# A change to a kernel

A Trainium2 kernel in raw Bass. Each change is traced through the code before it is run; then its result is given, and at the end why.

## The inputs

From the reference program:

~~~python
kernel_name = 'mk_perceiver_d2_seqx_r2_81bd69'
~~~

The reference program's inputs, by name, type and shape:

~~~text
x: float32 [4, 128, 512]
ctx_1024: float32 [4, 2048, 512]
mask_BxS2_bk0: bool [4, 2048]
L0_xattn_Wq: float32 [512, 512]
L0_xattn_bq: float32 [512]
L0_xattn_Wk: float32 [512, 512]
L0_xattn_bk: float32 [512]
L0_xattn_Wv: float32 [512, 512]
L0_xattn_bv: float32 [512]
L0_xattn_Wo: float32 [512, 512]
L0_xattn_bo: float32 [512]
L0_attn_mask: bool [1024, 1024]
L0_attn_Wq: float32 [512, 512]
L0_attn_bq: float32 [512]
L0_attn_Wk: float32 [512, 512]
L0_attn_bk: float32 [512]
L0_attn_Wv: float32 [512, 512]
L0_attn_bv: float32 [512]
L0_attn_Wo: float32 [512, 512]
L0_attn_bo: float32 [512]
L0_ffn_clip_x: float32 [1]
L0_ffn_clip_down: float32 [1]
L0_ffn_w_gate: float32 [1408, 512]
L0_ffn_w_up: float32 [1408, 512]
L0_ffn_w_down: float32 [512, 1408]
L1_xattn_ln_x_g: float32 [512]
L1_xattn_ln_x_b: float32 [512]
L1_xattn_ln_l_g: float32 [512]
L1_xattn_ln_l_b: float32 [512]
L1_xattn_Wq: float32 [512, 1024]
L1_xattn_Wkv: float32 [512, 2048]
L1_xattn_Wout: float32 [1024, 512]
L1_xattn_ln_o_g: float32 [512]
L1_xattn_ln_o_b: float32 [512]
L1_attn_W_qkv: float32 [1536, 512]
L1_attn_b_qkv: float32 [1536]
L1_ffn_w1: float32 [512, 2048]
L1_ffn_b1: float32 [2048]
L1_ffn_w2: float32 [2048, 512]
L1_ffn_b2: float32 [512]
~~~

## The kernel

This version passes the check below. Parts that the changes do not touch are left out, as marked.

~~~python
from contextlib import ExitStack
import concourse.bass as bass
from concourse import mybir
P = 128
B = 4
D = 512
KT = D // P
SKV = 2048
CH = 512
NCH = B * SKV // CH
H = 16
F0 = 1408
# ... lines 13 to 15 left out
BANK = 512
EPS = 1e-5
X_SCALE = 16.0
W_SCALE = 64.0
UNSCALE = 1.0 / (X_SCALE * W_SCALE)
# ... lines 21 to 35 left out
def before_last(c, n):
    return c + n < NCH if isinstance(c, int) else True
def batch_of(c):
    return c // (SKV // CH)
# ... lines 40 to 44 left out
    def sem(self, name):
        SPENT.append(self.nc.alloc_semaphore(f"{self.prefix}_{name}"))
        return SPENT[-1]
# ... lines 48 to 52 left out
def layer_norm(nc, g, name, src, z, zT=None, affine=None, loads=()):
    with ExitStack() as ctx:
# ... lines 55 to 60 left out
        with nc.Block() as block:
# ... lines 62 to 65 left out
            def _(dve):
# ... lines 67 to 76 left out
                for b in range(B):
                    nc.vector.tensor_scalar(z[:, b, :], src[:, b, :], mv[:, b, 0:1], rstd[:, b:b + 1],
                                            ALU.subtract, ALU.mult).then_inc(z_done, 1)
# ... lines 80 to 89 left out
            def _(act):
                act.wait_ge(var_done, 1)
                nc.scalar.activation(std[:], veps[:], ACT.Sqrt).then_inc(std_done, 1)
                if zT is not None:
                    for k in (0, 1):
# ... lines 95 to 97 left out
                        else:
                            nc.scalar.activation(zT[:, k, :], g.PS[:, k, :], ACT.Identity,
                                                 bias=affine[1][:, k:k + 1], scale=affine[0][:, k:k + 1])\
# ... lines 101 to 112 left out
    for dst, src, sem in loads:
# ... lines 114 to 136 left out
def add_product(nc, g, name, a, w, bias, loaded):
    with ExitStack() as ctx:
# ... lines 139 to 142 left out
        with nc.Block() as block:
# ... lines 144 to 164 left out
            def _(dve):
# ... lines 166 to 169 left out
                for b in range(B):
                    nc.vector.tensor_tensor(g.x[:, b, :], g.x[:, b, :], bias[:], ALU.add).then_inc(based, 1)
                dve.wait_ge(based, B)
                for b in range(B):
                    dve.wait_ge(product, b + 1)
                    nc.vector.tensor_tensor(g.x[:, b, :], g.PS[:, 4 + b, :], g.x[:, b, :], ALU.add)\
                        .then_inc(added, 1)
def context_attention_0(nc, g, d):
    DH, HG, W = D // H, 4, 33
    UNITS = 8
# ... lines 180 to 187 stand in the diff
        acc = m.sb("acc", [P, B, H, W])
        wk_hi, wk_lo = m.sb("wk_hi", [P, KT * D], F16), m.sb("wk_lo", [P, KT * D], F16)
        wv_hi, wv_lo = m.sb("wv_hi", [P, KT * D], F16), m.sb("wv_lo", [P, KT * D], F16)
        wk = [w[:].rearrange("p (k n) -> p k n", k=KT) for w in (wk_hi, wk_lo)]
        wv = [w[:].rearrange("p (k n) -> p k n", k=KT) for w in (wv_hi, wv_lo)]
        cf = [m.sb(f"cf{i}", [P, KT * CH]) for i in range(2)]
        loaded_c = [m.sem("loaded_c0"), m.sem("loaded_c1")]
        qs_in = m.sem("qs_in")
        with ExitStack() as sub:
# ... lines 197 to 206 left out
            layer_norm(nc, g, "a0ln", g.x, z, zT,
# ... lines 208 to 210 left out
                       + [(cf[e][:], d["ctxT"][e], loaded_c[e]) for e in range(2)])
# ... lines 212 to 215 left out
            with nc.Block() as block:
# ... lines 217 to 248 left out
                def _(act):
                    for i, hi in enumerate((wk_hi, wv_hi)):
                        act.wait_ge(w_in[i], 16)
                        nc.scalar.activation(hi[:], w_raw[:, i, :], ACT.Copy, scale=W_SCALE).then_inc(w_hi_done, 1)
                    act.wait_ge(scaled, 1)
                    for f in range(KT):
                        act.wait_ge(product, f + 1)
                        nc.scalar.activation(qf[:, f, :], g.PS[:, f, :], ACT.Identity, bias=bqs[:, f:f + 1],
                                             scale=DH ** -0.5).then_inc(q_done, 1)
# ... lines 258 to 262 left out
                def _(dve):
                    dve.wait_ge(loaded, 48)
                    nc.vector.tensor_scalar(bqs[:], bq[:], DH ** -0.5, None, ALU.mult).then_inc(scaled, 1)
                    for i, (hi, lo) in enumerate(((wk_hi, wk_lo), (wv_hi, wv_lo))):
                        dve.wait_ge(w_hi_done, i + 1)
                        nc.vector.scalar_tensor_tensor(out=lo[:], in0=w_raw[:, i, :], scalar=W_SCALE, in1=hi[:],
                                                       op0=ALU.mult, op1=ALU.subtract).then_inc(w_lo_done, 1)
                    for f in range(KT):
                        dve.wait_ge(hi_done, f + 1)
                        nc.vector.tensor_tensor(q_lo[:, f, :], qf[:, f, :], q_hi[:, f, :], ALU.subtract)\
# ... lines 273 to 276 left out
                    nc.vector.tensor_tensor(cq_lo[:], cq[:], cq_hi[:], ALU.subtract).then_inc(cq_lo_done, 1)
        with ExitStack() as sub:
            s = Memory(nc, sub, "a0c")
            c_hi = [s.sb(f"c_hi{i}", [P, KT, CH], F16) for i in range(2)]
            c_lo = [s.sb(f"c_lo{i}", [P, KT, CH], F16) for i in range(2)]
            k_hi, k_lo = s.sb("k_hi", [P, KT, CH], F16), s.sb("k_lo", [P, KT, CH], F16)
            ks = [s.sb(f"ks{i}", [P, HG, KT, CH], F16) for i in range(2)]
            v_hi = [s.sb(f"v_hi{i}", [P, CH // P, H, W], F16) for i in range(2)]
            v_lo = [s.sb(f"v_lo{i}", [P, CH // P, H, W], F16) for i in range(2)]
# ... lines 286 to 307 stand in the diff
            def bank_pair(u):
                s0 = S0 + 2 * (u % 2)
                return g.PS[:, s0:s0 + 2, :].rearrange("p a n -> p (a n)")
            with nc.Block() as block:
                @block.sync
                def _(sp):
                    def stack_keys(c):
                        e = c % 2
                        if c >= 2:
                            sp.wait_ge(scores, UNITS * (c - 1))
# ... lines 318 to 327 left out
                    for c in range(1, NCH):
                        if c + 1 < NCH:
                            sp.wait_ge(c_lo_done, KT * c)
                            sp.dma_start(cf[(c + 1) % 2][:], d["ctxT"][c + 1]).then_inc(loaded_c[(c + 1) % 2], 16)
                        stack_keys(c)
                @block.gpsimd
                def _(pool):
                    def context_hi(c, k):
                        e = c % 2
# ... lines 337 to 356 stand in the diff
                    pool.wait_ge(ones_set, 4)
                    for e in range(2):
                        nc.gpsimd.memset(ks[e][3 * DH:ROWS, :, :, :], 1.0).then_inc(ones_set, 1)
# ... lines 360 to 372 stand in the diff
                        act.wait_ge(k_product, KT * c + f + 1)
                        if c >= 1:
                            act.wait_ge(ks_in[(c - 1) % 2], 16 * COPIES * ((c - 1) // 2 + 1))
                        nc.scalar.activation(k_hi[:, f, :], g.PS[:, J0 + f % 2, :], ACT.Copy, scale=UNSCALE)\
                            .then_inc(k_hi_done, 1)
                    def value_hi(c, t):
                        act.wait_ge(v_product, 4 * c + t + 1)
                        if c >= 2:
                            act.wait_ge(outputs, UNITS * (c - 1))
                        nc.scalar.activation(v_hi[c % 2][:, t, :, 0:DH], g.PS[:, J0 + t % 2, :], ACT.Copy,
                                             scale=UNSCALE).then_inc(v_hi_done, 1)
                    def evacuate(c, n):
# ... lines 385 to 402 stand in the diff
                    nc.scalar.preload_act_table_set(LN_EXP_SET)
                    for n in range(8):
                        evacuate(0, n)
                    for c in range(NCH):
                        for u in range(UNITS):
                            if c + 1 < NCH and u >= 1:
                                evacuate(c + 1, u - 1)
                            below_zero(c, u)
                        if c + 1 < NCH:
# ... lines 412 to 423 stand in the diff
                            nc.vector.scalar_tensor_tensor(out=k_lo[:, n, :], in0=g.PS[:, J0 + n % 2, :],
                                                           scalar=UNSCALE, in1=k_hi[:, n, :], op0=ALU.mult,
                                                           op1=ALU.subtract).then_inc(k_lo_done, 1)
                        else:
                            t = n - 4
                            dve.wait_ge(v_hi_done, 4 * c + t + 1)
                            nc.vector.scalar_tensor_tensor(
# ... lines 431 to 468 stand in the diff
                                split_lo(c + 1, u - 1)
                            if before(c, u, 2):
# ... lines 471 to 478 stand in the diff
                    p_low(NCH - 1, UNITS - 2)
                    p_low(NCH - 1, UNITS - 1)
                    accumulate(NCH - 1)
                @block.tensor
                def _(pe):
                    def project(c, n):
                        e = c % 2
                        if n == 0:
                            pe.wait_ge(c_lo_done, KT * (c + 1))
# ... lines 488 to 496 left out
                        for i, j in ((0, 0), (0, 1), (1, 0)):
                            for k in range(KT):
                                x = (c_hi, c_lo)[j][e]
# ... lines 500 to 508 left out
                    def score(c, u):
# ... lines 510 to 512 left out
                        if before(c, u, 2):
                            pe.wait_ge(p_done, UNITS * c + u - 1)
# ... lines 515 to 517 left out
                            mm = nc.tensor.matmul(g.PS[:, S0 + 2 * (u % 2) + i // HG, j * P:(j + 1) * P],
                                                  ks[e][0:ROWS, j, f, t * P:(t + 1) * P],
                                                  qs[0:ROWS, j, f, b * P:(b + 1) * P], start=True, stop=True)
                        mm.then_inc(scores, 1)
                    def output(c, u):
                        e, t, half = c % 2, u // 2, u % 2
                        if u == 0:
# ... lines 525 to 531 stand in the diff
                                mm = nc.tensor.matmul(out, p[:, u % 4, h * P:(h + 1) * P],
                                                      v[e][:, t, 8 * half + h, :],
                                                      start=(u < 2 and h == 0 and step == 0),
                                                      stop=(u >= 6 and h == 7 and step == 2),
                                                      skip_group_check=True)
                        mm.then_inc(outputs, 1)
                    LAG = 3
# ... lines 539 to 541 left out
                    for c in range(NCH):
                        for u in range(UNITS):
                            score(c, u)
                            if c + 1 < NCH:
                                project(c + 1, u)
                            if before(c, u, LAG):
                                output(*before(c, u, LAG))
                    for u in range(UNITS - LAG, UNITS):
                        output(NCH - 1, u)
# ... lines 551 to 575 left out
def linear_attention_0(nc, g, d):
    DH, HG, W = D // H, 4, 33
    with ExitStack() as ctx:
# ... lines 579 to 582 left out
        with ExitStack() as sub:
# ... lines 584 to 586 left out
            bias, bv = s.sb("bias", [P, 2, KT]), s.sb("bv", [P, D])
            ex, pos = s.sb("ex", [P, 2 * KT, D]), s.sb("pos", [P, 2 * KT, D])
            w_in = [s.sem(f"w_in{i}") for i in range(3)]
            product, neg_done, exp_done, pos_done, phi_done = s.sem("product"), s.sem("neg_done"), s.sem("exp_done"), s.sem("pos_done"), s.sem("phi_done")
# ... lines 591 to 593 left out
            layer_norm(nc, g, "l0ln", g.x, z, zT,
                       loads=[weights(0, "L0a_wqT"), (bias[:, 0, :], d["L0a_bq"], w_in[0]),
                              weights(1, "L0a_wkT"), (bias[:, 1, :], d["L0a_bk"], w_in[1]),
                              weights(2, "L0a_wvT"), (bv[:], d["L0a_bv"].broadcast_to([P, D]), w_in[2])])
            with nc.Block() as block:
# ... lines 599 to 622 left out
                def _(act):
                    for n in range(2 * KT):
                        act.wait_ge(neg_done, n + 1)
                        nc.scalar.activation(ex[:, n, :], ex[:, n, :], ACT.Exp).then_inc(exp_done, 1)
                @block.vector
                def _(dve):
                    def both_signs(n):
                        y_bias = bias[:, n // KT, n % KT:n % KT + 1]
                        dve.wait_ge(product, n + 1)
                        dve.wait_ge(w_in[n // KT], 32)
                        nc.vector.tensor_scalar(ex[:, n, :], g.PS[:, n, :], y_bias, 0.0, ALU.add, ALU.min)\
                            .then_inc(neg_done, 1)
# ... lines 635 to 661 left out
        with ExitStack() as sub:
# ... lines 663 to 665 left out
            tri_in, scores, masked = s.sem("tri_in"), s.sem("scores"), s.sem("masked")
# ... lines 667 to 669 left out
            with nc.Block() as block:
# ... lines 671 to 676 left out
                def _(pe):
                    def score(n):
# ... lines 679 to 681 left out
                        nc.tensor.matmul(g.PS[:, n % 4, :], k[:, f, b * P:(b + 1) * P], q[:, b, f, :],
                                         start=True, stop=True).then_inc(scores, 1)
# ... lines 684 to 700 left out
                def _(dve):
# ... lines 702 to 716 left out
                    for n in range(B * KT):
                        dve.wait_ge(scores, n + 1)
# ... lines 719 to 728 left out
def quantised_weights(nc, g, d, raw, loaded, q, scales, loads):
    with ExitStack() as ctx:
# ... lines 731 to 737 left out
        before = {"w_gate": 0, "w_up": FT0, "w_down": 2 * FT0}
        with nc.Block() as block:
            @block.sync
            def _(sp):
                sp.wait_ge(int_done, before["w_up"])
# ... lines 743 to 762 left out
            def _(pool):
                for j, name in enumerate(names):
# ... lines 765 to 767 left out
                    for i in range(n):
                        pool.wait_ge(shifted, before[name] + i + 1)
# ... lines 770 to 785 left out
            def _(pe):
                for j, name in enumerate(names):
                    n = tiles[name]
                    o = ints[:].rearrange("p (i n) -> p i n", i=n)
                    for i in range(FT0):
                        pe.wait_ge(int_done, before[name] + (i + 1 if n == FT0 else KT))
# ... lines 792 to 798 left out
def quantised_ffn_0(nc, g, d):
    with ExitStack() as ctx:
# ... lines 801 to 831 left out
        with nc.Block() as block:
# ... lines 833 to 837 left out
            def _(pool):
                nc.gpsimd.memset(ones[:], 1.0).then_inc(ones_set, 1)
                for i in range(2):
# ... lines 841 to 843 left out
                    if i == 0:
                        for n, (hi, lo) in enumerate(g.next_weights):
# ... lines 846 to 852 left out
                            nc.gpsimd.tensor_tensor(lo[:], raw[:, n, :], hi[:], ALU.subtract).then_inc(w_lo_done, 1)
            @block.scalar
            def _(act):
                act.wait_ge(clip_in, 32)
                nc.scalar.activation(cexp[:], clip[:], ACT.Exp, scale=-1.0).then_inc(clip_exp, 1)
# ... lines 858 to 861 left out
                for i in range(FT0):
# ... lines 863 to 865 left out
                    nc.scalar.activation(sil[:, i % 2, :], g.PS[:, i % 4, :], ACT.Silu, scale=sgx[:, i:i + 1])\
                        .then_inc(sil_done, 1)
                for i in range(FT0):
                    act.wait_ge(hc_done, i + 1)
                    nc.scalar.activation(hq[:, i, :], hT[:, i, :], ACT.Copy, bias=-ROUND).then_inc(hq_done, 1)
            @block.vector
            def _(dve):
# ... lines 873 to 891 left out
                for b in range(B):
                    one(nc.vector.tensor_scalar(zt[:, b, :], z[:, b, :], inv[:, 0:1], 127.0, ALU.mult, ALU.min))
                    one(nc.vector.tensor_scalar(zt[:, b, :], zt[:, b, :], -128.0, ROUND, ALU.max, ALU.add))
                    nc.vector.tensor_scalar(zq[:, b, :], zt[:, b, :], ROUND, None, ALU.subtract).then_inc(zq_done, 1)
# ... lines 896 to 965 left out
def context_attention_1(nc, g, d):
    HF, DH, W = 2, 64, 65
    FT = H // HF
    NT = CH // P
    UNITS = 16
# ... lines 971 to 984 left out
    with ExitStack() as ctx:
# ... lines 986 to 988 left out
        x_hi = [m_.sb(f"x_hi{i}", [P, KT, CH], F16) for i in range(2)]
        x_lo = [m_.sb(f"x_lo{i}", [P, KT, CH], F16) for i in range(2)]
        gx, bx, maskc = m_.sb("gx", [P, KT]), m_.sb("bx", [P, KT]), m_.sb("maskc", [P, NCH * NT])
        negones = m_.sb("negones", [P, P], BF16)
        wk, wv = [[w[:].rearrange("p (k n) -> p k n", k=KT) for w in halves] for halves in g.next_weights]
        with ExitStack() as sub:
            s = Memory(nc, sub, "a1q")
            lT, wq, wq_in = s.sb("lT", [P, KT, D]), s.sb("wq", [P, KT, H * DH]), s.sem("wq_in")
            with ExitStack() as sub2:
# ... lines 998 to 1000 left out
                cols, mask8 = s2.sb("cols", [P, 2, KT]), s2.sb("mask8", [P, NCH * NT], U8)
                loaded, made = s2.sem("loaded"), s2.sem("made")
                with nc.Block() as block:
# ... lines 1004 to 1012 left out
                    def _(dve):
                        nc.vector.memset(negones[:], -1.0).then_inc(made, 1)
                        dve.wait_ge(loaded, 80)
                        nc.vector.tensor_scalar(gx[:], cols[:, 0, :], X_SCALE, None, ALU.mult).then_inc(made, 1)
                        nc.vector.tensor_scalar(bx[:], cols[:, 1, :], X_SCALE, None, ALU.mult).then_inc(made, 1)
# ... lines 1018 to 1024 left out
            with nc.Block() as block:
                @block.gpsimd
                def _(pool):
                    nc.gpsimd.memset(q_hi[:], 0.0).then_inc(cleared, 1)
                    nc.gpsimd.memset(q_lo[:], 0.0).then_inc(cleared, 1)
                    nc.gpsimd.tensor_scalar(x_hi[1][:], lT[:], X_SCALE, 0.0, ALU.mult, ALU.add).then_inc(x_hi_done, 1)
# ... lines 1031 to 1039 left out
                def _(act):
                    act.wait_ge(cleared, 2)
                    for f in range(FT):
                        act.wait_ge(product, f + 1)
                        nc.scalar.activation(qf[:, f, :], g.PS[:, f, :], ACT.Copy, scale=DH ** -0.5)\
# ... lines 1045 to 1051 left out
                def _(dve):
                    for f in range(FT):
                        for h in range(HF):
                            r = slice(h * DH, (h + 1) * DH)
                            dve.wait_ge(hi_done, HF * f + h + 1)
                            nc.vector.tensor_tensor(q_lo[r, :, f, h * P:(h + 1) * P],
                                                    qf[r, f, :].rearrange("p (b n) -> p b n", b=B),
                                                    q_hi[r, :, f, h * P:(h + 1) * P], ALU.subtract)\
                                .then_inc(lo_done, 1)
                    dve.wait_ge(x_hi_done, 1)
                    nc.vector.scalar_tensor_tensor(out=x_lo[1][:].rearrange("p k n -> p (k n)"),
                                                   in0=lT[:].rearrange("p k n -> p (k n)"), scalar=X_SCALE,
                                                   in1=x_hi[1][:].rearrange("p k n -> p (k n)"), op0=ALU.mult,
                                                   op1=ALU.subtract).then_inc(x_lo_done, 1)
# ... lines 1066 to 1082 left out
        with ExitStack() as sub:
            s = Memory(nc, sub, "a1c")
            cf = s.sb("cf", [P, NT, D])
            mask8 = [s.sb(f"mask8{i}", [P, CH], U8) for i in range(2)]
            maskr, junk = s.sb("maskr", [P, CH], BF16), s.sb("junk", [P, CH], BF16)
            xf = s.sb("xf", [P, 2, CH])
            k_hi = [s.sb(f"k_hi{i}", [P, FT, CH], F16) for i in range(2)]
            k_lo = [s.sb(f"k_lo{i}", [P, FT, CH], F16) for i in range(2)]
# ... lines 1091 to 1093 left out
            p_hi, p_lo = s.sb("p_hi", [P, 4, BANK], F16), s.sb("p_lo", [P, 4, BANK], F16)
# ... lines 1095 to 1108 left out
            def outputs_of(e, t, gq, n, first, last):
                for h in range(4 * gq, 4 * gq + 4):
                    at = (h % PER_BANK) * W
                    out = g.PS[:, O0 + h // PER_BANK, at:at + W]
                    for step, (p, v) in enumerate(((p_hi, v_hi), (p_lo, v_hi), (p_hi, v_lo))):
# ... lines 1114 to 1121 left out
            with ExitStack() as sub2:
# ... lines 1123 to 1127 left out
                diag_done, scores, exp_done = s2.sem("diag_done"), s2.sem("scores"), s2.sem("exp_done")
                p_hi_done, p_lo_done, outputs, acc_done = (s2.sem("p_hi_done"), s2.sem("p_lo_done"), s2.sem("outputs"),
                                                          s2.sem("acc_done"))
                with nc.Block() as block:
                    @block.sync
                    def _(sp):
                        load(sp, [(cf[:].rearrange("p t n -> p (t n)"), d["ctx"][0], loaded),
                                  (mask8[0][:], d["maskrow"][0].broadcast_to([P, CH]), mask_in[0])])
                    @block.gpsimd
                    def _(pool):
# ... lines 1138 to 1140 left out
                        for n in range(B * GQ):
# ... lines 1142 to 1144 left out
                            nc.gpsimd.tensor_scalar(p_hi[:, n % 4, :], pf[:, n % 2, :], 1.0, 0.0, ALU.mult, ALU.add)\
                                .then_inc(p_hi_done, 1)
                    @block.tensor
                    def _(pe):
# ... lines 1149 to 1168 left out
                        def score(n):
# ... lines 1170 to 1174 left out
                            scores_t(diag[b % 2], 1, lambda q, f: q[:, b, f, :], b, gq, 2 + n % 3)\
                                .then_inc(scores, 1)
                        def output(n):
# ... lines 1178 to 1180 left out
                            pe.wait_ge(p_lo_done, n + 1)
# ... lines 1182 to 1191 left out
                    def _(act):
                        nc.scalar.preload_act_table_set(LN_EXP_SET)
                        for f in range(8):
                            act.wait_ge(k_product, f + 1)
                            nc.scalar.activation(k_hi[1][:, f, :], g.PS[:, f % RING, :], ACT.Copy, scale=UNSCALE)\
                                .then_inc(k_hi_done, 1)
                        for n in range(8):
                            act.wait_ge(v_product, n + 1)
                            nc.scalar.activation(v_hi[1][:, n // 2, 8 * (n % 2):8 * (n % 2) + 8, 0:DH],
                                                 g.PS[:, (8 + n) % RING, :].rearrange("p (h n) -> p h n", h=8),
                                                 ACT.Copy, scale=UNSCALE).then_inc(v_hi_done, 1)
                        for n in range(B * GQ):
                            act.wait_ge(scores, n + 1)
                            if n >= 2:
                                act.wait_ge(p_lo_done, n - 1)
                            nc.scalar.activation(pf[:, n % 2, :], g.PS[:, 2 + n % 3, :], ACT.Exp).then_inc(exp_done, 1)
                    @block.vector
                    def _(dve):
                        for f in range(8):
                            dve.wait_ge(k_hi_done, f + 1)
                            nc.vector.scalar_tensor_tensor(out=k_lo[1][:, f, :], in0=g.PS[:, f % RING, :],
                                                           scalar=UNSCALE, in1=k_hi[1][:, f, :], op0=ALU.mult,
                                                           op1=ALU.subtract).then_inc(k_lo_done, 1)
                        for n in range(8):
                            dve.wait_ge(v_hi_done, n + 1)
                            at = (slice(None), n // 2, slice(8 * (n % 2), 8 * (n % 2) + 8), slice(0, DH))
                            nc.vector.scalar_tensor_tensor(
                                out=v_lo[1][at], in0=g.PS[:, (8 + n) % RING, :].rearrange("p (h n) -> p h n", h=8),
                                scalar=UNSCALE, in1=v_hi[1][at], op0=ALU.mult, op1=ALU.subtract).then_inc(v_lo_done, 1)
                        def new_top(b):
# ... lines 1222 to 1234 left out
                            if b >= 2:
                                dve.wait_ge(scores, GQ * (b - 1))
# ... lines 1237 to 1249 left out
                        for n in range(B * GQ):
                            if n % GQ == 0 and n // GQ + 1 < B:
                                new_top(n // GQ + 1)
                            dve.wait_ge(p_hi_done, n + 1)
                            nc.vector.tensor_tensor(p_lo[:, n % 4, :], pf[:, n % 2, :], p_hi[:, n % 4, :],
                                                    ALU.subtract).then_inc(p_lo_done, 1)
# ... lines 1256 to 1258 left out
            stats_done, aggr_done, var_done, ln_done, y0_done = (s.sem(n) for n in (
                "stats_done", "aggr_done", "var_done", "ln_done", "y0_done"))
# ... lines 1261 to 1267 left out
            scores, exp_done, p_hi_done, p_lo_done = s.sem("scores"), s.sem("exp_done"), s.sem("p_hi_done"), s.sem("p_lo_done")
            outputs, scaled, acc_done, passed = s.sem("outputs"), s.sem("scaled"), s.sem("acc_done"), s.sem("passed")
            act_passed, dve_passed, sp_passed = s.sem("act_passed"), s.sem("dve_passed"), s.sem("sp_passed")
            def whole(chunk, eng):
                chunk(0, 0)
                chunk(1, 1)
                with eng.Fori(1, NCH // 2 - 1) as i:
                    chunk(i * 2, 0)
                    chunk(i * 2 + 1, 1)
                chunk(NCH - 2, 0)
                chunk(NCH - 1, 1)
            with nc.Block() as block:
                @block.sync
                def _(sp):
                    def load_context(c, e):
# ... lines 1283 to 1287 left out
                        sp.dma_start(cf[:].rearrange("p t n -> p (t n)"), d["ctx"][c] if isinstance(c, int)
# ... lines 1289 to 1295 left out
                        sp.dma_start(mask8[e][:], row.broadcast_to([P, CH])).then_inc(mask_in[e], 16)
                    whole(load_context, sp)
                @block.gpsimd
                def _(pool):
# ... lines 1300 to 1307 left out
                    def context_hi(c, e, k):
                        pool.wait_ge(x_done, 4 * c + k + 1)
                        if at_least(c, 2):
                            pool.wait_ge(v_product, 8 * (c - 1))
                        gate()
                        nc.gpsimd.tensor_scalar(x_hi[e][:, k, :], xf[:, k % 2, :], 1.0, 0.0, ALU.mult, ALU.add)\
                            .then_inc(x_hi_done, 1)
# ... lines 1315 to 1329 left out
                    def chunk(c, e):
                        for v in range(UNITS):
# ... lines 1332 to 1335 left out
                            nc.gpsimd.tensor_scalar(p_hi[:, v % 4, :], pf[:, v % 2, :], 1.0, 0.0, ALU.mult, ALU.add)\
                                .then_inc(p_hi_done, 1)
# ... lines 1338 to 1345 left out
                def _(act):
                    def context_f32(c, k):
# ... lines 1348 to 1351 left out
                        nc.scalar.activation(xf[:, k % 2, :], g.PS[:, bank, :], ACT.Identity,
                                             bias=bx[:, k:k + 1], scale=gx[:, k:k + 1]).then_inc(x_done, 1)
                    def evacuate(c, e, n):
                        if n < 8:
                            act.wait_ge(k_product, 8 * c + n + 1)
                            if at_least(c, 2):
                                act.wait_ge(scores, UNITS * (c - 1))
                            nc.scalar.activation(k_hi[e][:, n, :], g.PS[:, ring_bank("keys", n), :], ACT.Copy, scale=UNSCALE)\
                                .then_inc(k_hi_done, 1)
                        else:
# ... lines 1362 to 1365 left out
                            nc.scalar.activation(v_hi[e][:, n // 2, 8 * (n % 2):8 * (n % 2) + 8, 0:DH],
                                                 g.PS[:, ring_bank("values", n), :].rearrange("p (h n) -> p h n", h=8),
                                                 ACT.Copy, scale=UNSCALE).then_inc(v_hi_done, 1)
                    def inverse_root(c):
                        act.wait_ge(var_done, c + 1)
                        nc.scalar.activation(lnv[:], veps[:], ACT.Ln).then_inc(ln_done, 1)
                        act.wait_ge(ln_done, c + 1)
                        nc.scalar.activation(y0[:], lnv[:], ACT.Exp, scale=-0.5).then_inc(y0_done, 1)
# ... lines 1374 to 1386 left out
                    def chunk(c, e):
                        for v in range(UNITS):
# ... lines 1389 to 1392 left out
                            act.wait_ge(scores, UNITS * c + v + 1)
                            if at_least(c, 1) or v >= 2:
                                act.wait_ge(p_lo_done, UNITS * c + v - 1)
                            act.sem_inc(act_passed, 1)
                            nc.scalar.activation(pf[:, v % 2, :], g.PS[:, S0 + v % 2, :], ACT.Exp,
                                                 bias=maskc[:, bass.ds(c * NT + v // 4, 1)]).then_inc(exp_done, 1)
# ... lines 1399 to 1406 left out
                def _(dve):
                    def moments(c, t):
# ... lines 1409 to 1412 left out
                        nc.vector.bn_stats(stats[:, t, :], cf[:, t, :]).then_inc(stats_done, 1)
# ... lines 1414 to 1437 left out
                    def context_lo(c, e, k):
                        dve.wait_ge(x_hi_done, 4 * c + k + 1)
                        nc.vector.tensor_tensor(x_lo[e][:, k, :], xf[:, k % 2, :], x_hi[e][:, k, :], ALU.subtract)\
                            .then_inc(x_lo_done, 1)
                    def split_lo(c, e, n):
                        if n < 8:
                            dve.wait_ge(k_hi_done, 8 * c + n + 1)
                            nc.vector.scalar_tensor_tensor(out=k_lo[e][:, n, :], in0=g.PS[:, ring_bank("keys", n), :],
                                                           scalar=UNSCALE, in1=k_hi[e][:, n, :], op0=ALU.mult,
                                                           op1=ALU.subtract).then_inc(k_lo_done, 1)
                        else:
# ... lines 1449 to 1451 left out
                            nc.vector.scalar_tensor_tensor(
                                out=v_lo[e][at],
                                in0=g.PS[:, ring_bank("values", n), :].rearrange("p (h n) -> p h n", h=8),
                                scalar=UNSCALE, in1=v_hi[e][at], op0=ALU.mult, op1=ALU.subtract).then_inc(v_lo_done, 1)
# ... lines 1456 to 1468 left out
                    def new_top(c, e, gq):
# ... lines 1470 to 1479 left out
                        nc.vector.tensor_tensor(drop[:, hs], tb, topb[:, hs], ALU.subtract).then_inc(drop_done, 1)
                        if at_least(c, 2):
                            dve.wait_ge(scores, UNITS * (c - 1))
# ... lines 1483 to 1489 left out
                    def p_low(c, v):
                        dve.wait_ge(p_hi_done, UNITS * c + v + 1)
                        nc.vector.tensor_tensor(p_lo[:, v % 4, :], pf[:, v % 2, :], p_hi[:, v % 4, :], ALU.subtract)\
                            .then_inc(p_lo_done, 1)
# ... lines 1494 to 1554 left out
                def _(pe):
# ... lines 1556 to 1603 left out
                    def score(c, e, v):
# ... lines 1605 to 1609 left out
                        scores_t(diag[e], e, lambda q, f: q[:, bass.ds(batch_of(c), 1), f, :].rearrange("p a n -> p (a n)"),
                                 v // 4, v % 4, S0 + v % 2).then_inc(scores, 1)
                    def output(c, e, v):
# ... lines 1613 to 1616 left out
                        pe.wait_ge(p_lo_done, UNITS * c + v + 1)
# ... lines 1618 to 1688 left out
def self_attention_1(nc, g, d):
    DH, HG, W = D // H, 4, 33
    with ExitStack() as ctx:
        m = Memory(nc, ctx, "s1")
        qT, kd, v = m.sb("qT", [P, KT, D]), m.sb("kd", [P, B, KT, HG * P]), m.sb("v", [P, B, H, W])
        with ExitStack() as sub:
            s = Memory(nc, sub, "s1q")
            z, zT = s.sb("z", [P, B, D]), s.sb("zT", [P, KT, D])
            w, bias = s.sb("w", [P, KT, 3 * D]), s.sb("bias", [P, 3 * D])
# ... lines 1698 to 1714 left out
            def rotate(eng, ops, i, b, parts, turned_done):
# ... lines 1716 to 1719 left out
                if b >= 2:
                    eng.wait_ge(turned_done, 2 * (b - 1))
# ... lines 1722 to 1725 left out
                eng.wait_ge(parts, 4 * (b + 1))
                ops.tensor_tensor(dst[:, :, :, 0], a[:, :, :, 0], t[:, :, :, 0], ALU.subtract).then_inc(turned_done, 1)
                ops.tensor_tensor(dst[:, :, :, 1], a[:, :, :, 1], t[:, :, :, 1], ALU.add).then_inc(turned_done, 1)
            with nc.Block() as block:
# ... lines 1730 to 1763 left out
                def _(act):
                    for f in range(KT):
                        act.wait_ge(turned, f + 1)
                        nc.scalar.activation(qT[:, f, :], g.PS[:, f, :], ACT.Copy, scale=DH ** -0.5).then_inc(q_out, 1)
# ... lines 1768 to 1790 left out
        with ExitStack() as sub:
# ... lines 1792 to 1795 left out
            scores, top_done, less_done, exp_done = (s.sem(n) for n in ("scores", "top_done", "less_done", "exp_done"))
            turned, copied, outputs, rec_done, y_done, x_done = (s.sem(n) for n in (
                "turned", "copied", "outputs", "rec_done", "y_done", "x_done"))
            with nc.Block() as block:
                @block.tensor
                def _(pe):
                    def score(n):
# ... lines 1803 to 1805 left out
                        nc.tensor.matmul(g.PS[:, n % 3, :], qT[:, f, b * P:(b + 1) * P], kd[:, b, f, :],
                                         start=True, stop=True).then_inc(scores, 1)
# ... lines 1808 to 1845 left out
                def _(dve):
# ... lines 1847 to 1860 left out
                    for n in range(N + 5):
                        if n < N:
                            bank = g.PS[:, n % 3, :].rearrange("p (h n) -> p h n", h=HG)
                            dve.wait_ge(scores, n + 1)
# ... lines 1865 to 1868 left out
                            nc.vector.tensor_tensor(p[:, n % 4, :].rearrange("p (h n) -> p h n", h=HG), bank,
                                                    top[:, n, :].unsqueeze(2).to_broadcast([P, HG, P]),
                                                    ALU.subtract).then_inc(less_done, 1)
                        if n >= 6 and n % 2 == 0:
                            normalise((n - 6) // 2)
def fixed_point_ffn_1(nc, g, d):
    ONE = 256.0
    with ExitStack() as ctx:
# ... lines 1877 to 1897 left out
        with nc.Block() as block:
# ... lines 1899 to 1924 left out
            def _(act):
                act.wait_ge(based, 3)
                def first(f):
# ... lines 1928 to 1930 left out
                    nc.scalar.activation(u[:, f % R, :], g.PS[:, f % 4, :], ACT.Identity, bias=b1s[:, f:f + 1],
                                         scale=ONE).then_inc(u_done, 1)
                def ends(f):
# ... lines 1934 to 1936 left out
                    nc.scalar.activation(g0[:, f % R, :], k[:, f % R, :], ACT.Gelu, scale=0.25).then_inc(g0_done, 1)
# ... lines 1938 to 1956 left out
            def _(dve):
# ... lines 1958 to 1960 left out
                for f in range(FT1):
# ... lines 1962 to 1964 left out
                    nc.vector.tensor_scalar(U, U, ROUND, ROUND, ALU.add, ALU.subtract).then_inc(h_done, 1)
# ... lines 1966 to 1972 left out
                    nc.vector.tensor_scalar(K, K, ROUND, ROUND, ALU.add, ALU.subtract).then_inc(k_done, 1)
# ... lines 1974 to 1978 left out
                    nc.vector.tensor_tensor(G1, G1, G0, ALU.subtract).then_inc(rise_done, 1)
# ... lines 1980 to 2111 left out
~~~

## The check

Each version is built for the chip and then run in the instruction-level simulator with its race detector on. The run must end, and the outputs must be finite and agree with the reference within bounds. A version can fail by a data race, a semaphore race, a deadlock, NaN or inf, wrong values, a read of memory that it has not written, or a refusal by the build. The simulator fills memory that was never written with NaN and refuses most reads of bytes that still belong to an earlier tile.

## Change 1, to the kernel above

~~~diff
--- before.py
+++ after.py
@@ -180,8 +180,6 @@
     S0, J0, O0 = 0, 4, 6
     ROWS = 3 * DH + 2
     COPIES = 3 * HG
-    MIN_ON_DVE = (2, 6)
-    LOW_ON_POOL = (3, 7)
     with ExitStack() as ctx:
         m = Memory(nc, ctx, "a0")
         qs = m.sb("qs", [P, HG, KT, D], F16)
@@ -286,22 +284,14 @@
             r = s.sb("r", [P, 4, 2 * BANK])
             p_hi, p_lo = s.sb("p_hi", [P, 4, 2 * BANK], F16), s.sb("p_lo", [P, 4, 2 * BANK], F16)
             ones_set, c_hi_done, c_lo_done = s.sem("ones_set"), s.sem("c_hi_done"), s.sem("c_lo_done")
+            c_scaled = s.sem("c_scaled")
             k_product, v_product = s.sem("k_product"), s.sem("v_product")
             k_hi_done, k_lo_done, ks_in = s.sem("k_hi_done"), s.sem("k_lo_done"), [s.sem("ks_in0"), s.sem("ks_in1")]
             v_hi_done, v_lo_done = s.sem("v_hi_done"), s.sem("v_lo_done")
             scores, neg_done, ln_done, exp_done = s.sem("scores"), s.sem("neg_done"), s.sem("ln_done"), s.sem("exp_done")
-            min_done, p_done, p_hi_done = s.sem("min_done"), s.sem("p_done"), s.sem("p_hi_done")
-            low_v, low_p = s.sem("low_v"), s.sem("low_p")
+            p_done, p_hi_done = s.sem("p_done"), s.sem("p_hi_done")
+            p_lo_done = s.sem("p_lo_done")
             outputs, acc_done = s.sem("outputs"), s.sem("acc_done")
-            ON_ACT = [u for u in range(UNITS) if u not in MIN_ON_DVE]
-            LOW_ON_DVE = [u for u in range(UNITS) if u not in LOW_ON_POOL]
-            def place(c, u, units):
-                return len(units) * c + len([x for x in units if x <= u])
-            def low_wait(eng, c, u):
-                if u in LOW_ON_POOL:
-                    eng.wait_ge(low_p, place(c, u, LOW_ON_POOL))
-                else:
-                    eng.wait_ge(low_v, place(c, u, LOW_ON_DVE))
             def before(c, u, n):
                 i = UNITS * c + u - n
                 return (i // UNITS, i % UNITS) if i >= 0 else None
@@ -337,20 +327,26 @@
                         pool.wait_ge(loaded_c[e], 16 * (c // 2 + 1))
                         if c >= 2:
                             pool.wait_ge(v_product, 4 * (c - 1))
-                        nc.gpsimd.tensor_scalar(c_hi[e][:, k, :], cf[e][:, k * CH:(k + 1) * CH], X_SCALE, 0.0,
-                                                ALU.mult, ALU.add).then_inc(c_hi_done, 1)
+                        x = cf[e][:, k * CH:(k + 1) * CH]
+                        nc.gpsimd.tensor_scalar(x, x, X_SCALE, 0.0, ALU.mult, ALU.add).then_inc(c_scaled, 1)
+                        pool.wait_ge(c_scaled, KT * c + k + 1)
+                        nc.gpsimd.tensor_scalar(c_hi[e][:, k, :], x, 1.0, 0.0, ALU.mult, ALU.add)\
+                            .then_inc(c_hi_done, 1)
                     def p_high(c, u):
                         pool.wait_ge(p_done, UNITS * c + u + 1)
                         if before(c, u, 4):
                             pool.wait_ge(outputs, UNITS * c + u - 3)
                         nc.gpsimd.tensor_scalar(p_hi[:, u % 4, :], r[:, u % 4, :], 1.0, 0.0, ALU.mult, ALU.add)\
                             .then_inc(p_hi_done, 1)
-                    def p_low(c, u):
-                        pool.wait_ge(p_hi_done, UNITS * c + u + 1)
-                        nc.gpsimd.tensor_tensor(p_lo[:, u % 4, :], r[:, u % 4, :], p_hi[:, u % 4, :], ALU.subtract)\
-                            .then_inc(low_p, 1)
+                    def context_lo(c, k):
+                        e = c % 2
+                        pool.wait_ge(c_hi_done, KT * c + k + 1)
+                        nc.gpsimd.tensor_tensor(c_lo[e][:, k, :], cf[e][:, k * CH:(k + 1) * CH], c_hi[e][:, k, :],
+                                                ALU.subtract).then_inc(c_lo_done, 1)
                     for k in range(KT):
                         context_hi(0, k)
+                    for k in range(KT):
+                        context_lo(0, k)
                     for e in range(2):
                         nc.gpsimd.memset(v_hi[e][:, :, :, W - 1:W], 1.0).then_inc(ones_set, 1)
                         nc.gpsimd.memset(v_lo[e][:, :, :, W - 1:W], 0.0).then_inc(ones_set, 1)
@@ -360,13 +356,17 @@
                     pool.wait_ge(ones_set, 6)
                     for k in range(KT):
                         context_hi(1, k)
+                    for k in range(KT):
+                        context_lo(1, k)
                     for c in range(NCH):
                         for u in range(UNITS):
                             p_high(c, u)
-                            if u in LOW_ON_POOL:
-                                p_low(c, u)
-                            if c + 2 < NCH and 1 <= u < KT + 1:
-                                context_hi(c + 2, u - 1)
+                            if c + 2 < NCH and u % 2 == 1:
+                                context_hi(c + 2, u // 2)
+                            if c + 2 < NCH and u % 2 == 0 and u >= 2:
+                                context_lo(c + 2, u // 2 - 1)
+                        if c + 2 < NCH:
+                            context_lo(c + 2, KT - 1)
                 @block.scalar
                 def _(act):
                     def key_hi(c, f):
@@ -385,18 +385,12 @@
                         key_hi(c, n) if n < 4 else value_hi(c, n - 4)
                     def below_zero(c, u):
                         if before(c, u, 4):
-                            low_wait(act, *before(c, u, 4))
-                        if u in MIN_ON_DVE:
-                            act.wait_ge(min_done, place(c, u, MIN_ON_DVE))
-                            nc.scalar.activation(r[:, u % 4, :], r[:, u % 4, :], ACT.Ln, scale=-1.0, bias=1.0)\
-                                .then_inc(ln_done, 1)
-                        else:
-                            act.wait_ge(scores, UNITS * c + u + 1)
-                            nc.scalar.activation(r[:, u % 4, :], bank_pair(u), ACT.Relu, scale=-1.0, bias=1.0)\
-                                .then_inc(neg_done, 1)
-                            act.wait_ge(neg_done, place(c, u, ON_ACT))
-                            nc.scalar.activation(r[:, u % 4, :], r[:, u % 4, :], ACT.Ln, bias=1.0)\
-                                .then_inc(ln_done, 1)
+                            act.wait_ge(p_lo_done, UNITS * c + u - 3)
+                        act.wait_ge(scores, UNITS * c + u + 1)
+                        nc.scalar.activation(r[:, u % 4, :], bank_pair(u), ACT.Relu, scale=-1.0, bias=1.0)\
+                            .then_inc(neg_done, 1)
+                        act.wait_ge(neg_done, UNITS * c + u + 1)
+                        nc.scalar.activation(r[:, u % 4, :], r[:, u % 4, :], ACT.Ln, bias=1.0).then_inc(ln_done, 1)
                         act.wait_ge(ln_done, UNITS * c + u + 1)
                         nc.scalar.activation(r[:, u % 4, :], r[:, u % 4, :], ACT.Exp, scale=-1.0)\
                             .then_inc(exp_done, 1)
@@ -412,12 +406,6 @@
                             evacuate(c + 1, UNITS - 1)
                 @block.vector
                 def _(dve):
-                    def context_lo(c, k):
-                        e = c % 2
-                        dve.wait_ge(c_hi_done, KT * c + k + 1)
-                        nc.vector.scalar_tensor_tensor(out=c_lo[e][:, k, :], in0=cf[e][:, k * CH:(k + 1) * CH],
-                                                       scalar=X_SCALE, in1=c_hi[e][:, k, :],
-                                                       op0=ALU.mult, op1=ALU.subtract).then_inc(c_lo_done, 1)
                     def split_lo(c, n):
                         if n < 4:
                             dve.wait_ge(k_hi_done, 4 * c + n + 1)
@@ -431,38 +419,24 @@
                                 out=v_lo[c % 2][:, t, :, 0:DH],
                                 in0=g.PS[:, J0 + t % 2, :].rearrange("p (h n) -> p h n", h=H), scalar=UNSCALE,
                                 in1=v_hi[c % 2][:, t, :, 0:DH], op0=ALU.mult, op1=ALU.subtract).then_inc(v_lo_done, 1)
-                    def below_zero(c, u):
-                        if u in MIN_ON_DVE:
-                            dve.wait_ge(scores, UNITS * c + u + 1)
-                            if before(c, u, 4):
-                                low_wait(dve, *before(c, u, 4))
-                            nc.vector.tensor_scalar(r[:, u % 4, :], bank_pair(u), -1.0, 0.0, ALU.add, ALU.min)\
-                                .then_inc(min_done, 1)
                     def larger(c, u):
                         dve.wait_ge(exp_done, UNITS * c + u + 1)
                         nc.vector.tensor_tensor(r[:, u % 4, :], bank_pair(u), r[:, u % 4, :], ALU.max)\
                             .then_inc(p_done, 1)
                     def p_low(c, u):
-                        if u in LOW_ON_POOL:
-                            return
                         dve.wait_ge(p_hi_done, UNITS * c + u + 1)
                         nc.vector.tensor_tensor(p_lo[:, u % 4, :], r[:, u % 4, :], p_hi[:, u % 4, :], ALU.subtract)\
-                            .then_inc(low_v, 1)
+                            .then_inc(p_lo_done, 1)
                     def accumulate(c):
                         for half in range(2):
                             dve.wait_ge(outputs, UNITS * c + 7 + half)
                             a = acc[:, c // 4, 8 * half:8 * half + 8, :].rearrange("p h n -> p (h n)")
                             nc.vector.tensor_tensor(a, g.PS[:, O0 + half, 0:8 * W], a, ALU.add)\
                                 .then_inc(acc_done, 1)
-                    for k in range(KT):
-                        context_lo(0, k)
                     for n in range(8):
                         split_lo(0, n)
-                    for k in range(KT):
-                        context_lo(1, k)
                     for c in range(NCH):
                         for u in range(UNITS):
-                            below_zero(c, u)
                             if before(c, u, 1):
                                 larger(*before(c, u, 1))
                             if c + 1 < NCH and u >= 1:
@@ -471,8 +445,6 @@
                                 p_low(*before(c, u, 2))
                             if u == 2 and c >= 1:
                                 accumulate(c - 1)
-                            if c + 2 < NCH and u >= 4:
-                                context_lo(c + 2, u - 4)
                         if c + 1 < NCH:
                             split_lo(c + 1, UNITS - 1)
                     larger(NCH - 1, UNITS - 1)
@@ -525,7 +497,7 @@
                             pe.wait_ge(v_lo_done, 4 * c + 4)
                         if u < 2 and c >= 1:
                             pe.wait_ge(acc_done, 2 * (c - 1) + half + 1)
-                        low_wait(pe, c, u)
+                        pe.wait_ge(p_lo_done, UNITS * c + u + 1)
                         for h in range(8):
                             out = g.PS[:, O0 + half, h * W:(h + 1) * W]
                             for step, (p, v) in enumerate(((p_hi, v_hi), (p_lo, v_hi), (p_hi, v_lo))):
~~~

### Trace

**Step 1. Hunks in order.**
- Constants: `MIN_ON_DVE` and `LOW_ON_POOL` go.
- Semaphores: `c_scaled` and `p_lo_done` arrive; `min_done`, `low_v`, `low_p` and the helpers `place` and `low_wait` go.
- Pool: `context_hi` scales `cf[e]` in place, then casts to `c_hi`. `context_lo` moves here from the Vector queue, and pool's `p_low` goes. The two prologues and the unit schedule change.
- Scalar: `below_zero` takes the Relu, Ln, Exp path for all 8 units. It touches `r`, banks S0 to S0+3 and `neg_done`.
- Vector: `context_lo` and `below_zero` go; `p_low` now runs for every unit and increments `p_lo_done`.
- Tensor: `output` waits on `p_lo_done`.

**Step 2. Names and operands.** `before` stays and is used by the pool, scalar, vector and tensor queues. Every printed use of `low_wait`, `place`, `low_v`, `low_p` and `min_done` is inside a hunk that removes it. Lines 488 to 496 and 500 to 514 are partly left out and are not guessed at. The semaphore count falls by one and no buffer is added, so space does not grow. The new pool operands are `cf` (fp32 SBUF), `c_hi` and `c_lo` (fp16 SBUF). The removed pool `p_low` used the same fp32 minus fp16 into fp16 form. No PSUM operand reaches pool, which matters because the Trainium skill's PSUM page says GpSimd can never touch it.

**Step 3. Is the in-place scale ordered with its readers on pool?** The Trainium skill's GPSIMD page warns that consecutive Pool instructions are not a barrier between the cores. For c=0, k=0 the scale increments `c_scaled` to 1, and `pool.wait_ge(c_scaled, KT * c + k + 1)` waits for 1 before the cast. The cast increments `c_hi_done`. `context_lo(0,0)` waits for `c_hi_done` at 1 before it reads `cf` and `c_hi`. For c=5, k=2 the target is 23 on both; 5 earlier chunks give 20 increments and k=0 to 2 give 3. The sequence hi(0), lo(0), hi(1), lo(1), then c+2 in order keeps both counters monotonic, and pool alone increments them. The read-after-write chain holds.

**Step 4. Are all pieces issued once?** For chunk c+2: u=1, 3, 5, 7 issue hi k=0, 1, 2, 3. u=2, 4, 6 issue lo k=0, 1, 2. The line after the unit loop issues lo k=3. Each lo follows its hi. The last trip is c=13 for chunk 15 (NCH = 4*2048/512 = 16). `c_lo_done` ends at 64, which is what `project(15,0)` asks for: KT*16 = 64.

**Step 5. Can the next DMA overwrite `cf` while it is in use, or see it scaled twice?** `sp.wait_ge(c_lo_done, KT * c)` precedes the load of chunk c+1, which shares its buffer with chunk c-1. At sp's c=1 the wait is 4, meaning all lo(0) are complete. Each lo completed after its cast, and each cast after its scale, so every access to the old buffer precedes the DMA. Pool in turn waits on `loaded_c[e]` at 16*(c//2+1): chunk 2 needs 32 on parity 0, reached only by that second DMA. The scaling then applies to fresh data once.

**Step 6. `c_hi` and `c_lo` reuse.** `context_hi(c+2)` waits for `v_product` at 4*(c+1), that is every value product of chunk c. Those are the last projections of the chunk on TensorE. The move took `c_lo` writes to pool, where the wait precedes them in pool's own queue: `context_lo` follows `context_hi` of the same k. On the reading side `project` waits for `c_lo_done` at KT*(c+1). lo waited for `c_hi_done`, so that single wait also covers `c_hi`.

**Step 7. Does the later lo deadlock the tensor queue?** At (c,0) TensorE issues `score(c,0)` and then `project(c+1,0)`, which needs lo(c+1,3). Pool issues that after `p_high(c-1,7)`.
- `p_high(c-1,7)` needs `p_done` for (c-1,7) and `outputs` at 8(c-1)+4.
- Outputs through (c-1,4) were issued at (c-1,7), before the blocked project.
- `p_done` for (c-1,7) comes from `larger` at the Vector queue's (c,0), after `split_lo(c,7)`. That needs ACT's `evacuate(c,7)`, after `below_zero(c-1,7)`, which waits for `p_lo_done` at 8(c-1)+4.
- Unit (c-1,3) gets `p_low` at the Vector queue's (c-1,5), earlier.
- `project(c,7)` was issued at (c-1,7).

None of these needs `project(c+1,0)`. For c=0, lo(1) is already in pool's prologue.

**Step 8. Pool blocked on the load at (c,1).** Chunk c+2 loads in sp's trip c+1, after `stack_keys(c)`. For c=2 that needs `scores` at 8 (chunk 0) and the keys of chunk 2, projected during chunk 1; `c_lo_done` must be 12, which pool reached before its own trip 2. `v_product` at 12 comes from chunk 1's trip on TensorE. All lie behind pool's position, so there is no cycle. Part of `stack_keys` is left out.

**Step 9. `r` slots and `p_lo_done`.** ACT at (c,u) waits for 8c+u-3. At c=0, u=4 that is 1, so slot 0 was consumed by `p_low(0,0)`, which itself waited for the cast by pool. The Vector queue reaches `p_low(0,0)` at u=2, needing `larger(0,1)` and `split_lo(1,1)` first; ACT issues evacuate(1,1) at u=2. No dependence on ACT's u=4 appears. At c=1, u=0 the wait is 5, issued by the Vector queue at (0,6). The tail issues `p_low` for units 6 and 7 of chunk 15, reaching 128.

Does `p_lo[:, u % 4]` get overwritten under a matmul? `p_high` waits for `outputs` at 8c+u-3 and `p_low` waits for `p_hi_done`, so the previous reader is done.

**Step 10. Banks.** Relu reads `bank_pair(u)` after `scores`; `larger(u-1)` reads the other pair. `larger(u)` runs after `exp_done`, so after Relu. `score(u)` waits for `p_done` at 8c+u-1, covering unit u-2's Relu and `larger`. Removing the Vector minimum deletes a bank reader and adds none there. J0 readers are untouched: ACT then Vector through `k_hi_done` and `v_hi_done`.

**Step 11. Values.** Relu(1-s), then Ln(y+1), then Exp(-y), gives 1/(2-s) below 1. The removed path gave Ln(1-min(s-1,0)), the same quantity. `neg_done` counts every unit, so 8c+u+1 is right. X_SCALE is 16, a power of two, so the in-place scale is exact in fp32 and the lo part equals the former fused result.

**Step 12. Weighing.** No fault followed from the printed lines. The riskiest new access is pool's in-place write of `cf`, closed by `pool.wait_ge(c_scaled, KT * c + k + 1)` and by sp's `c_lo_done` wait. The remaining doubt lies in left-out lines that might use a removed name. The forecast is a pass.

Verdict before the run: it passes the check (chance of passing: 91 in 100).

### Result

The version passed the check. It also gave the right result on a Trainium2 chip.

## Why change 1 passed

A near version deadlocked:

~~~text
DeadlockException: Deadlock detected!
simulate(): machine quiescent with 19 timeline(s) still parked — deadlock:
  core 0 I-1412: parked on SemWait { wait: SyncWait { sync_type: semaphore, id: 131, ant_name: Some("a0c_k_product"), wait_mode: sem_ge_imm, wait_value: Some(5), wait_reg: None }, receive_overhead_ns: 4 }
  core 0 I-2674: parked on SemWait { wait: SyncWait { sync_type: semaphore, id: 133, ant_name: Some("a0c_k_hi_done"), wait_mode: sem_ge_imm, wait_value: Some(5), wait_reg: None }, receive_overhead_ns: 7 }
[cut]
~~~

From that version to this one:

~~~diff
--- before.py
+++ after.py
@@ -357,9 +357,9 @@
                     for k in range(KT):
                         context_hi(1, k)
+                    for k in range(KT):
+                        context_lo(1, k)
                     for c in range(NCH):
                         for u in range(UNITS):
                             p_high(c, u)
-                            if c == 0 and u < KT:
-                                context_lo(1, u)
                             if c + 2 < NCH and u % 2 == 1:
                                 context_hi(c + 2, u // 2)
~~~

The easiest place to break was the order of chunk 1's low halves on the pool queue. `project` at `n == 0` waits on `pe.wait_ge(c_lo_done, KT * (c + 1))`, which is 8 for chunk 1. TensorE issues `project(1, 0)` right after `score(0, 0)`. The passing version issues all four `context_lo(1, k)` before the unit loop, and for c=1 they wait on nothing from that loop.

The near version put `context_lo(1, u)` behind `p_high(0, u)`. `p_high(0, 0)` can run, so `context_lo(1, 0)` follows and `c_lo_done` reaches 5. `p_high(0, 1)` then needs `larger(0, 1)`, hence `score(0, 1)`. TensorE issues that score after `project(1, 0)`, which still waits for 8: a cycle.

The message agrees. `a0c_k_product` is awaited at 5, which is `key_hi(1, 0)` on ACT; `a0c_k_hi_done` at 5 is, likely, `split_lo(1, 0)` on the Vector queue. The waits on TensorE and pool are cut from the message, so the closing edges are read from the code. The deciding rule comes from the code: each queue issues in program order, so a wait must not sit ahead of the work that meets it. The chip result was right.

The trace in hindsight. Step 7 decided it: "For c=0, lo(1) is already in pool's prologue" is the very line the near version lacks, and its walk for later chunks covers the same ring. One clause is false: step 10 says that removing the Vector minimum "adds none there", but on units 2 and 6 ACT's Relu now reads the bank pair where only the Vector queue read it before. The waits that step 10 lists order that read too, so its conclusion stands. Recounted: `c_lo_done` ends at 64, `p_lo_done` at 128, and the wait at c=5, k=2 is 23.

Step 12 ranked the in-place write of `cf` as riskiest, although the near failure was in the order of step 7. Step 8 left part of `stack_keys` open, and step 12 left the unseen lines; the passing run settles both for the simulator.

To carry over. When producers move to another in-order queue, trace the first trip separately: if the consumer needs a whole chunk's count before it issues its next unit, the first chunks' pieces must not sit behind waits on that consumer's later units.
